# A change to a kernel

A Trainium2 kernel in raw Bass. Each change is traced through the code before it is run; then its result is given, and at the end why.

## The inputs

The reference program's inputs, by name, type and shape:

~~~text
x: float32 [4, 1024, 256]
ctx_1024: float32 [4, 77, 256]
g_xattn: float32 [1]
g_ffn: float32 [1]
L0_xattn_Wq: float32 [256, 256]
L0_xattn_Wk: float32 [256, 256]
L0_xattn_Wv: float32 [256, 256]
L0_xattn_Wo: float32 [256, 256]
L0_xattn_bq: float32 [256]
L0_xattn_bk: float32 [256]
L0_xattn_bv: float32 [256]
L0_xattn_bo: float32 [256]
L0_ffn_Wg: float32 [256, 8]
L0_ffn_W1: float32 [8, 256, 512]
L0_ffn_W2: float32 [8, 512, 256]
~~~

## The kernel

This version passes the check below. Parts that the changes do not touch are left out, as marked.

~~~python
from contextlib import ExitStack
import numpy as np
import concourse.bass as bass
from concourse import mybir
F32 = mybir.dt.float32
F32R = mybir.dt.float32r
BF16 = mybir.dt.bfloat16
I32 = mybir.dt.int32
ALU = mybir.AluOpType
ACT = mybir.ActivationFunctionType
AX = mybir.AxisListType
P = 128
B, S, D = 4, 1024, 256
KEYS = 77
HEADS, DH = 16, 16
E, H = 8, 512
EPS = 1e-5
LOW = -3e38
N = B * S
NT = N // P
DC = D // P
HC = H // P
UNITS = 2 * NT
UH = HEADS // 2
QH = UH // 2
HALF = P // 2
LONG = 64
SHORT = KEYS - LONG
PITCH = 16
HP = 78
MAIN = QH * LONG
KW = MAIN + UH * PITCH
CHUNKS = UH // 2
KC = CHUNKS + 1
VW = DH + 1
GT = 2
NG = NT // GT
GPB = NG // B
CHOICES = 2
NJ = (CHOICES * N + E * (P - 1)) // P
TPE = N // P
SIZES = [4] * 7 + [2, 2]
GROUPS = [(sum(SIZES[:i]), n) for i, n in enumerate(SIZES)]
RMAX = max(SIZES)
NB = E * TPE
BC = NB // P
YB = 6
YS = 4
FULL_AT = 16
STARTS = [0, CHOICES * FULL_AT - E, NJ]
JW = max(STARTS[1], STARTS[2] - STARTS[1])
TABLE = [47, 75]
TABLE_READ = [53, 80]
TABLE_USE = [56, 82]
FFN = UNITS
XBUF = 5
XG = 6
RL = 4
HW = 512
# ... lines 60 to 88 left out
def build(nc, x, ctx_in, g_xattn, g_ffn, wq, wk, wv, wo, bq, bk, bv, bo, wg, w1, w2, consts, out):
    _, at = constants()
    xn2_dram = nc.dram_tensor("xn2_scratch", (N, D), F32).ap()
    list_dram = nc.dram_tensor("list_scratch", (E * N, 2), F32).ap()
    x1_dram = nc.dram_tensor("x1_scratch", (N, D), F32).ap()
    y_dram = nc.dram_tensor("y_scratch", ((CHOICES * TPE + 2) * P, D), F32).ap()
# ... lines 95 to 102 left out
    with ctx:
        def sem(name):
            return ctx.enter_context(nc.semaphore(name))
        def place(stack, name, shape, dt=F32):
            return stack.enter_context(nc.sbuf_tensor(name, shape, dt))
        cst = place(ctx, "cst", [P, at["heads"][0]])
        C = lambda name: cst[:, at[name][0]:at[name][1]]
# ... lines 110 to 124 left out
        scale = place(ctx, "scale", [P, RMAX])
# ... lines 126 to 132 left out
        EW = DC * H
# ... lines 134 to 163 left out
        expert_at = place(ctx, "expert_at", [1, NJ], I32)
        block_at = place(ctx, "block_at", [JW, 1], I32)
        lists = place(ctx, "lists", [P, P, 2])
        with ExitStack() as middle:
            khi0 = place(middle, "khi0", [P, DC, KW], F32R)
            klo0 = place(middle, "klo0", [P, DC, KW], F32R)
            long0 = place(middle, "long0", [P, 2, CHUNKS, 2 * VW])
            short0 = place(middle, "short0", [P, 2, UH * VW])
            gap = place(middle, "gap", [P, 3 * HC * D - 2 * DC * KW - 2 * CHUNKS * 2 * VW - 2 * UH * VW])
            xn = place(middle, "xn", [P, GT, D])
            gap2 = place(middle, "gap2", [P, HC * D - GT * D])
            wqhi = place(middle, "wqhi", [P, DC, D], F32R)
            wqlo = place(middle, "wqlo", [P, DC, D], F32R)
            xnThi = place(middle, "xnThi", [P, DC, GT * P], F32R)
            xnTlo = place(middle, "xnTlo", [P, DC, GT * P], F32R)
            qhi0 = place(middle, "qhi0", [P, DC, GT * P], F32R)
            qlo0 = place(middle, "qlo0", [P, DC, GT * P], F32R)
            qhi1 = place(middle, "qhi1", [P, DC, GT * P], F32R)
            qlo1 = place(middle, "qlo1", [P, DC, GT * P], F32R)
        w2lo = place(ctx, "w2lo", [P, E * HC * D], F32R)
        xg = [place(ctx, f"xg{i}", [P, D]) for i in range(XG)]
        with ExitStack() as a:
            khi1 = place(a, "khi1", [P, DC, KW], F32R)
            klo1 = place(a, "klo1", [P, DC, KW], F32R)
            probT = [place(a, f"probT{i}", [P, KC, GT * P]) for i in range(2)]
            wohi = place(a, "wohi", [P, DC, D], F32R)
            wolo = place(a, "wolo", [P, DC, D], F32R)
            long1 = place(a, "long1", [P, 2, CHUNKS, 2 * VW])
            short1 = place(a, "short1", [P, 2, UH * VW])
            heads = place(a, "heads", [P, KW], F32R)
            top = [[place(a, f"top{i}{j}", [P, P]) for j in range(GT)] for i in range(2)]
            topT = place(a, "topT", [P, GT * P], F32R)
            xs = [place(a, f"xs{i}", [P, GT, D]) for i in range(XBUF)]
            wg_sb = place(a, "wg_sb", [P, DC, E])
            bo_sb = place(a, "bo_sb", [P, D])
            bq_sb = place(a, "bq_sb", [P, DC])
            bk_sb = place(a, "bk_sb", [P, DC])
            attn = place(a, "attn", [P, GT, D])
            attnThi = place(a, "attnThi", [P, DC, GT * P], F32R)
            attnTlo = place(a, "attnTlo", [P, DC, GT * P], F32R)
            xn2 = place(a, "xn2", [P, GT, D])
            xn2T = place(a, "xn2T", [P, DC, GT * P])
            recip = place(a, "recip", [P, GT * UH])
            st1 = place(a, "st1", [P, GT, 6])
            mv1 = place(a, "mv1", [P, GT, 2])
            ve1 = place(a, "ve1", [P, GT])
            rs1 = place(a, "rs1", [P, GT])
            nr1 = place(a, "nr1", [P, GT])
            st2 = place(a, "st2", [P, GT, 6])
            mv2 = place(a, "mv2", [P, GT, 2])
            ve2 = place(a, "ve2", [P, GT])
            rs2 = place(a, "rs2", [P, GT])
            nr2 = place(a, "nr2", [P, GT])
            exponent = place(a, "exponent", [P, GT])
        khi, klo, qhi, qlo = [khi0, khi1], [klo0, klo1], [qhi0, qhi1], [qlo0, qlo1]
        v_long, v_short = [long0, long1], [short0, short1]
        xgThi = [place(ctx, f"xgThi{i}", [P, DC, P], F32R) for i in range(2)]
        xgTlo = [place(ctx, f"xgTlo{i}", [P, DC, P], F32R) for i in range(2)]
        hrelu = place(ctx, "hrelu", [P, H])
        hsq = [place(ctx, f"hsq{i}", [P, H]) for i in range(2)]
# ... lines 224 to 228 left out
        pair = [ctx.enter_context(nc.psum_tensor(f"pair{i}", [P, 2, HW], F32)) for i in range(4)]
        bank = [pair[i // 2][:, i % 2, :] for i in range(8)]
# ... lines 231 to 236 left out
        d_raw = [sem(f"d_raw{i}") for i in range(2)]
        v_w2lo, a_w2hi = sem("v_w2lo"), sem("a_w2hi")
        p_init, p_xb, p_wlo = (sem("p_" + n) for n in ("init", "xb", "wlo"))
        p_kblock, p_klo, p_wqo, v_bo, v_bvw, v_ctxT, t_bo, a_wq, a_wo, d_heads, a_heads = (
            sem(n) for n in ("p_kblock", "p_klo", "p_wqo", "v_bo", "v_bvw", "v_ctxT", "t_bo", "a_wq", "a_wo", "d_heads",
                             "a_heads"))
        p_own, p_nr1, p_nr2, p_copies = (sem("p_" + n) for n in ("own", "nr1", "nr2", "copies"))
        a_xn, a_xn2 = (sem("a_" + n) for n in ("xn", "xn2"))
        v_bn1, v_bn2, v_max, v_recip, v_ones, v_xnT, v_q = (
            sem("v_" + n) for n in ("bn1", "bn2", "max", "recip", "ones", "xnT", "q"))
        t_ctx, t_k, t_v = (sem("t_" + n) for n in ("ctx", "k", "v"))
        t_xnT, t_q, t_max, t_top, t_score, t_pv, t_attnT, t_wo, t_xn2T, t_logit = (
            sem("t_" + n) for n in ("xnT", "q", "max", "top", "score", "pv", "attnT", "wo", "xn2T", "logit"))
        a_tanh, a_ctxT, a_kT, a_khi = (sem("a_" + n) for n in ("tanh", "ctxT", "kT", "khi"))
        a_xnT, a_q, a_top, a_exp, a_attnT, a_xn2T, a_whi = (
            sem("a_" + n) for n in ("xnT", "q", "top", "exp", "attnT", "xn2T", "whi"))
        v_init, v_kblock, v_klo, v_vals, v_var1, v_attn, v_attnT = (
            sem("v_" + n) for n in ("init", "kblock", "klo", "vals", "var1", "attn", "attnT"))
# ... lines 255 to 270 left out
        SLOTS = range(-7, TABLE_USE[1] + 2)
        UB = UNITS // B
        EARLY, LATE = SLOTS[0] + 1, -3
        def group_at(s, lag):
            g, off = divmod(s - lag, 2 * GT)
            return g if not off and 0 <= g < NG else None
# ... lines 277 to 287 left out
        logit_group = lambda s: group_at(s, 10)
        def half_at(s, lag):
            v, odd = divmod(s - lag, GT)
            return v if not odd and 0 <= v < UNITS // GT else None
        def unit(u):
            return u if 0 <= u < UNITS else None
# ... lines 294 to 297 left out
        def unit_parts(u):
            v, i = divmod(u, GT)
            g, c = divmod(v, 2)
            return v, i, g, c
        def route_at(s, lag):
            for r, (t0, n) in enumerate(GROUPS):
                if s == 2 * (t0 + n - 1) + 9 + lag:
                    return r
# ... lines 306 to 321 left out
        def sum_after(t):
            t0, n = next(g for g in GROUPS if g[0] <= t < sum(g))
            return min(NJ, max(STARTS[1] + E, CHOICES * (t0 + n) + E - 1))
        def plan_sums():
            at_tile = {}
            for t in range(NT):
                j = max(sum_after(t) + 4, max(at_tile) + 1 if at_tile else 0)
                at_tile[j] = t
            return at_tile
        sum_at = plan_sums()
        def y_load_at(t):
            free = [j + 1 for j in sum_at if sum_at[j] == t - YB]
            return max([sum_after(t) + 3] + free)
        def table_at(s, lag):
            for ph in range(2):
                if s == TABLE[ph] + lag:
                    return ph
        table_read = lambda s: TABLE_READ.index(s) if s in TABLE_READ else None
        table_use = lambda s: TABLE_USE.index(s) if s in TABLE_USE else None
        ffn_at = lambda s: s - FFN - 3 if s >= FFN else None
        FFN_REST = range(ffn_at(SLOTS[-1]) + 1, NJ + 2)
        def w2_piece(s, lag):
            k, odd = divmod(s - UNITS + 15 - lag, 2)
            return k if not odd and 0 <= k < E else None
        def value_step(s):
            for b in range(B):
                at_slots = [-2, 0] if b == 0 else [UB * b - 10, UB * b - 6]
                if s in at_slots:
                    return 2 * b + at_slots.index(s)
        def key_step(s):
            for b in range(B):
                for c in range(DC):
                    if s == (c - 5 if b == 0 else UB * b - 12 + 4 * c):
                        return b, c
        def key_split(s):
            step = key_step(s)
            if step and step[0] == 0:
                return step
            step = key_step(s - 1)
            return step if step and step[0] else None
        def weight_piece(s):
            return s // 5 if s % 5 == 2 and 0 <= s // 5 < E else None
        def shared_steps(s):
            steps = (("xn2T", xn2T_group(s)), ("xnT", xnT_group(s)), ("top", top_half(s)), ("q", q_group(s)),
                     ("count", count_group(s)), ("block", table_at(s, 3)), ("lists", table_use(s)), ("value", value_step(s)),
                     ("logit", logit_group(s)), ("attnT", attnT_group(s)), ("wo", wo_group(s)))
            return [step for step in steps if step[1] is not None]
# ... lines 369 to 376 left out
        def route_plan(s):
            plan = []
            for lag in reversed(range(len(route_steps))):
                r = route_at(s, lag)
                if r is not None:
                    plan += [name and (name, r) for name in route_steps[lag] if r or name != "opened"]
            return plan
        route_order = [step for s in SLOTS for step in route_plan(s) if step]
        routed_at = {step: n + 2 for n, step in enumerate(route_order)}
        ROUTED = 1 + len(route_order)
        x1_stores = [len(range(i, NG, XBUF)) for i in range(XBUF)]
        def part_of(w, e):
            return w[:, e * EW:(e + 1) * EW]
        def key_block(b, c):
            k = kT[:, c, b * KEYS:(b + 1) * KEYS]
            return ((kblock[:, 0:MAIN].rearrange("p (h k) -> p h k", k=LONG),
                     k[:, 0:LONG].unsqueeze(1).broadcast_to([P, QH, LONG]), C("own4").unsqueeze(2).broadcast_to([P, QH, LONG])),
                    (kblock[:, MAIN:KW].rearrange("p (h k) -> p h k", k=PITCH)[:, :, 0:SHORT],
                     k[:, LONG:KEYS].unsqueeze(1).broadcast_to([P, UH, SHORT]), C("own8").unsqueeze(2).broadcast_to([P, UH, SHORT])))
        def ctx_copies(c):
            return ctxT[:, c, :, :], bank[c][:, 0:B * KEYS].rearrange("p (b k) -> p b k", k=KEYS)
        block = ctx.enter_context(nc.Block())
        @block.sync
        def _(sp):
            sp.dma_start(cst[:, :], consts[:, 0:at["heads"][0]]).then_inc(d_const, 16)
            sp.dma_start(wk_sb[:, :, :], wk.rearrange("(c p) n -> p c n", p=P)).then_inc(d_wk, 16)
            def load_x(g):
                if g >= XBUF:
                    sp.wait_ge(d_x1[g % XBUF], 16 * (g // XBUF))
                    sp.wait_ge(a_xn2, g - XBUF + 1)
                sp.dma_start(xs[g % XBUF][:, :, :], x_rows[:, GT * g:GT * g + GT, :]).then_inc(d_x[g % XBUF], 16)
# ... lines 408 to 410 left out
            for c in range(DC):
                sp.dma_start(bq_sb[:, c:c + 1], bq[c * P:(c + 1) * P].unsqueeze(1)).then_inc(d_bq, 16)
            load_x(1)
            sp.dma_start(wo_sb[:, :, :], wo.rearrange("(c p) n -> p c n", p=P)).then_inc(d_wo, 16)
            sp.dma_start(wg_sb[:, :, :], wg.rearrange("(c p) n -> p c n", p=P)).then_inc(d_wo, 16)
            sp.dma_start(heads_sb[:, :], consts[:, at["heads"][0]:at["fill"][0]]).then_inc(d_heads, 16)
            for g in range(2, XBUF):
                load_x(g)
            def load_w1(k):
                if k >= 2:
                    sp.wait_ge(p_wlo, k - 1)
                sp.dma_start(raw[k % 2][:, :].rearrange("p (c n) -> p c n", c=DC),
                             w1[k].rearrange("(c p) n -> p c n", p=P)).then_inc(d_raw[k % 2], 16)
# ... lines 424 to 427 left out
            def load_w2(k):
                if k < 2:
                    sp.wait_ge(p_wlo, E - 1 + k)
                else:
                    sp.wait_ge(v_w2lo, k - 1)
                sp.dma_start(raw[k % 2][:, :].rearrange("p (c n) -> p c n", c=HC),
                             w2[k].rearrange("(c p) n -> p c n", p=P)).then_inc(d_raw[k % 2], 16)
# ... lines 435 to 456 left out
            def load_x1(t):
                if t >= YB:
                    sp.wait_ge(d_out[t % YB], 16 * (t // YB))
                sp.dma_start(x1s[t % YB][:, :], x1_rows[:, t, :]).then_inc(d_x1s[t % YB], 16)
            def load_y(t):
                for i in range(2):
                    sp.wait_ge(d_y[i], 16 * len(range(i, sum_after(t), 2)))
                if t >= YB:
                    sp.wait_ge(v_sum, CHOICES * (t - YB + 1))
                sp.dma_start(ys[t % YB][:, :, :], y_rows[:, t, :, :]).then_inc(d_ys[t % YB], 16)
            def store_sum(t):
                sp.wait_ge(v_sum, CHOICES * (t + 1))
                sp.dma_start(out_rows[:, t, :], x1s[t % YB][:, :]).then_inc(d_out[t % YB], 16)
            sp.wait_ge(v_logit, NG)
            for t in range(YB):
                load_x1(t)
# ... lines 473 to 479 left out
                        load_y(t)
            for i in range(YB):
                sp.wait_ge(d_out[i], 16 * len(range(i, NT, YB)))
        @block.gpsimd
        def _(pool):
            pool.memset(counters[:, 1, :], 1.0).then_inc(p_init, 1)
            pool.memset(exponent[:, :], -0.5).then_inc(p_init, 1)
            for c in range(DC):
                pool.dma_start(bk_sb[:, c:c + 1], bk[c * P:(c + 1) * P].unsqueeze(1)).then_inc(d_bk, 16)
            for c in range(DC):
                pool.dma_start(bv_sb[:, c:c + 1], bv[c * P:(c + 1) * P].unsqueeze(1)).then_inc(d_bv, 16)
            for pair_ in top:
                for tile in pair_:
                    pool.memset(tile[:, :], 0.0).then_inc(p_init, 1)
            pool.memset(ctx_short[:, :, :, :, :], 0.0).then_inc(p_init, 1)
            pool.wait_ge(p_init, 2)
            own = [0]
            def link(ins):
                own[0] += 1
                ins.then_inc(p_own, 1)
                pool.wait_ge(p_own, own[0])
            def scales(mv, ve, rs, nr, done):
                n = ve.shape[1]
                link(pool.tensor_scalar(ve, mv[:, :, 1], EPS, None, ALU.add))
                link(pool.tensor_tensor(rs, ve, exponent[:, 0:n], ALU.pow))
                for i in range(n):
                    ins = pool.tensor_scalar(nr[:, i:i + 1], mv[:, i, 0:1], rs[:, i:i + 1], -1.0, ALU.mult, ALU.mult)
                ins.then_inc(done, 1)
            def gather(i):
                if i >= XG:
                    pool.wait_ge(t_xgT, i - XG + 1)
                pool.wait_ge(v_gather, 1 + (i >= STARTS[1]))
                pool.indirect_dma_start(xg[i % XG][:, :], None, xn2_dram[0:P * (FULL_AT if i < STARTS[1] else NT), :],
                                        bass.IndirectOffsetOnAxis(ap=gather_at[:, i:i + 1], axis=0)).then_inc(d_xg[i % XG], 16)
            def ffn(j):
                i = j + 2 + XG
                if XG - 1 <= i < NJ:
                    if i == STARTS[1]:
                        pool.wait_ge(d_xn2, 16 * NG)
                    gather(i)
                i = j - 2
# ... lines 521 to 526 left out
            for s in SLOTS:
                if s > FFN:
                    ffn(ffn_at(s))
                g = norm2_stats(s)
                if g is not None:
                    pool.wait_ge(v_var2, g + 1)
                    pool.wait_ge(a_xn2, g)
                    scales(mv2[:, :, :], ve2[:, :], rs2[:, :], nr2[:, :], p_nr2)
                g = norm1_stats(s)
                if g is not None:
                    pool.wait_ge(v_var1, g + 1)
                    pool.wait_ge(a_xn, g)
                    scales(mv1[:, :, :], ve1[:, :], rs1[:, :], nr1[:, :], p_nr1)
                step = key_split(s)
# ... lines 541 to 548 left out
                if step and step[0]:
# ... lines 550 to 552 left out
                    for out_, k, own_ in key_block(b, c):
                        ins = pool.tensor_tensor(out_, k, own_, ALU.mult)
                    ins.then_inc(p_kblock, 1)
                if s == EARLY:
                    pool.wait_ge(p_init, 7)
                    pool.wait_ge(a_ctxT, 1)
                    pool.wait_ge(v_ctxT, 1)
                    for c in range(DC):
                        pool.tensor_copy(ctx_long[:, c, :, :, :],
                                         ctxT[:, c, :, 0:LONG].unsqueeze(2).broadcast_to([P, B, P // LONG, LONG]))
                        pool.tensor_copy(ctx_short[:, c, :, :, 0:SHORT],
                                         ctxT[:, c, :, LONG:KEYS].unsqueeze(2).broadcast_to([P, B, P // PITCH, SHORT])
                                         ).then_inc(p_copies, 1)
                    pool.wait_ge(a_wq, 1)
                    pool.tensor_tensor(wqlo[:, :, :], wq_sb[:, :, :], wqhi[:, :, :].bitcast(F32), ALU.subtract).then_inc(p_wqo, 1)
# ... lines 568 to 605 left out
        def _(act):
# ... lines 607 to 644 left out
            for s in SLOTS:
# ... lines 646 to 660 left out
                if g is not None:
                    act.wait_ge(t_xnT, g + 1)
                    act.wait_ge(t_q, g)
                    act.activation(xnThi[:, :, :].rearrange("p c n -> p (c n)"), shared_place["xnT", g],
                                   ACT.Copy).then_inc(a_xnT, 1)
                g = q_group(s)
                if g is not None:
                    act.wait_ge(t_q, g + 1)
                    if g >= 2:
                        act.wait_ge(t_score, 2 * (g - 1))
                    for c in range(DC):
                        ins = act.activation(qhi[g % 2][:, c, :], shared_place["q", g][:, c * GT * P:(c + 1) * GT * P],
                                             ACT.Identity, bias=bq_sb[:, c:c + 1])
                    ins.then_inc(a_q, 1)
                v = top_half(s)
                if v is not None:
                    act.wait_ge(t_top, v + 1)
                    act.wait_ge(t_score, v)
                    act.activation(topT[:, :], shared_place["top", v][:, 0:GT * P], ACT.Copy, scale=-1.0).then_inc(a_top, 1)
                g = norm2_apply(s)
                if g is not None:
                    act.wait_ge(p_nr2, g + 1)
                    act.wait_ge(d_xn2, 16 * g)
                    act.wait_ge(t_xn2T, g)
                    for i in range(GT):
                        ins = act.activation(xn2[:, i, :], xs[g % XBUF][:, i, :], ACT.Identity,
                                             bias=nr2[:, i:i + 1], scale=rs2[:, i:i + 1])
                    ins.then_inc(a_xn2, 1)
                g = norm1_apply(s)
                if g is not None:
                    act.wait_ge(p_nr1, g + 1)
                    act.wait_ge(d_x[g % XBUF], 16 * (g // XBUF + 1))
                    act.wait_ge(t_xnT, g)
                    for i in range(GT):
                        ins = act.activation(xn[:, i, :], xs[g % XBUF][:, i, :], ACT.Identity,
                                             bias=nr1[:, i:i + 1], scale=rs1[:, i:i + 1])
                    ins.then_inc(a_xn, 1)
                v = score_half(s)
                if v is not None:
                    act.wait_ge(t_score, v + 1)
                    if v >= 2:
                        act.wait_ge(t_pv, v - 1)
                    act.activation(probT[v % 2][:, 0:CHUNKS, :].rearrange("p n q -> p (n q)"),
                                   pair[1][:, :, :].rearrange("p j n -> p (j n)"), ACT.Exp, scale=DH ** -0.5)
                    act.activation(probT[v % 2][:, CHUNKS, :], bank[4][:, 0:GT * P], ACT.Exp,
                                   scale=DH ** -0.5).then_inc(a_exp, 1)
                step = key_split(s)
                if step:
                    b, c = step
                    n = DC * b + c
                    if b:
# ... lines 712 to 715 left out
                if s == EARLY:
                    act.wait_ge(d_bk, 16 * DC)
                    for c in range(DC):
                        act.wait_ge(t_k, c + 1)
                        act.activation(kT[:, c, :], bank[2 + c][:, 0:B * KEYS], ACT.Identity,
                                       bias=bk_sb[:, c:c + 1]).then_inc(a_kT, 1)
                    act.wait_ge(d_wo, 32)
                    act.activation(wohi[:, :, :], wo_sb[:, :, :], ACT.Copy).then_inc(a_wo, 1)
                    act.wait_ge(d_heads, 16)
                    act.activation(heads[:, :], heads_sb[:, :], ACT.Copy).then_inc(a_heads, 1)
                    act.wait_ge(d_gate, 32)
                    act.activation(tg[:, :], gates[:, :], ACT.Tanh).then_inc(a_tanh, 1)
                r = route_at(s, 2)
                if r is not None:
                    n = GROUPS[r][1]
                    act.wait_ge(v_route, routed_at["part", r])
                    act.activation(share[r % 2][:, 0:n, :], share[r % 2][:, 0:n, :], ACT.Exp).then_inc(a_share, 1)
                k = weight_piece(s)
                if k is not None:
# ... lines 735 to 751 left out
        def _(pe):
            def three_pass(dst, hi_l, lo_l, hi_r, lo_r, n):
                passes = [(l, r) for l, r in ((hi_l, hi_r), (hi_l, lo_r), (lo_l, hi_r))]
                for k in range(n):
                    for i, (l, r) in enumerate(passes):
                        mm = pe.matmul(dst, l(k), r(k), start=(k == 0 and i == 0), stop=(k == n - 1 and i == 2))
                return mm
# ... lines 759 to 780 left out
            def take_shared():
                if shared_n[0] >= 2:
                    what, n = shared_order[shared_n[0] - 2]
                    if what == "count":
                        pe.wait_ge(v_route, routed_at["count", n])
                    else:
                        pe.wait_ge(drained_by[what], n + 1)
                shared_n[0] += 1
            weights_at = [None] * NJ
            def ffn(j):
# ... lines 791 to 825 left out
                if 0 <= i < NJ:
# ... lines 827 to 834 left out
                    mm.then_inc(t_y, 1)
            def row_tiles(dst, stationary, moving, start, stop):
                for j in range(2):
                    rows_ = slice(j * HALF, (j + 1) * HALF)
                    mm = pe.matmul(dst(j), stationary[rows_], moving[rows_], start=start, stop=stop)
                return mm
            for s in SLOTS:
# ... lines 842 to 853 left out
                if g is not None:
                    take_shared()
                    pe.wait_ge(a_xn, g + 1)
                    for c in range(DC):
                        for i in range(GT):
                            mm = pe.transpose(shared_place["xnT", g][:, (c * GT + i) * P:(c * GT + i + 1) * P],
                                              xn[:, i, c * P:(c + 1) * P], ident)
                    mm.then_inc(t_xnT, 1)
                v = score_half(s)
                if v is not None:
# ... lines 864 to 871 left out
                        if b == 0:
                            pe.wait_ge(v_klo, c + 1)
                        else:
                            pe.wait_ge(p_klo, DC * (b - 1) + c + 1)
                    passes = ((khi[b % 2][:, c, :], qhi[g % 2][:, c, :]), (khi[b % 2][:, c, :], qlo[g % 2][:, c, :]),
                              (klo[b % 2][:, c, :], qhi[g % 2][:, c, :]), (heads[:, :], topT[:, :]))
                    for n in range(2):
                        for i, (k, q) in enumerate(passes):
                            row_tiles(lambda j: pair[1][:, j, n * GT * P:(n + 1) * GT * P], k[:, n * P:(n + 1) * P], q,
                                      i == 0, i == 3)
                    for i, (k, q) in enumerate(passes):
                        mm = pe.matmul(bank[4][:, 0:GT * P], k[:, MAIN:KW], q, start=(i == 0), stop=(i == 3))
                    mm.then_inc(t_score, 1)
                v = top_half(s)
                if v is not None:
                    take_shared()
                    pe.wait_ge(v_max, GT * (v + 1))
                    for i in range(GT):
# ... lines 890 to 924 left out
                if v is not None:
# ... lines 926 to 929 left out
                    if v % (2 * GPB) == 0:
                        pe.wait_ge(v_vals, 2 * (b + 1))
                        pe.wait_ge(v_ones, 1)
                    for i in range(GT):
                        dst = bank[5][:, i * UH * VW:(i + 1) * UH * VW]
                        for n in range(CHUNKS):
                            pe.matmul(dst[:, 2 * n * VW:2 * (n + 1) * VW], probT[v % 2][:, n, i * P:(i + 1) * P],
                                      v_long[b % 2][:, c, n, :], start=(n == 0), stop=False)
                        mm = pe.matmul(dst, probT[v % 2][:, CHUNKS, i * P:(i + 1) * P], v_short[b % 2][:, c, :],
                                       start=False, stop=True)
                    mm.then_inc(t_pv, 1)
                r = count_group(s)
                if r is not None:
                    n = GROUPS[r][1]
                    take_shared()
                    pe.wait_ge(v_route, routed_at["both", r])
                    if r == 0:
                        pe.wait_ge(v_counters, 1)
                        pe.wait_ge(p_init, 1)
                    dst = shared_place["count", r][:, 0:(n + 1) * E].rearrange("p (t e) -> p t e", e=E)
                    pe.matmul(dst[:, 0:n, :], counters[:, 0, :], both[:, 0:n, :], start=True, stop=(n == 1))
# ... lines 951 to 980 left out
                if n is not None:
                    b, part = divmod(n, 2)
                    take_shared()
                    pe.wait_ge(p_copies, 2)
                    keys = (ctx_long, ctx_short)[part]
                    for d in range(DC):
# ... lines 987 to 1023 left out
        def _(dve):
            own = [0]
            def link(ins):
                own[0] += 1
                ins.then_inc(v_own, 1)
                dve.wait_ge(v_own, own[0])
# ... lines 1030 to 1096 left out
            dve.tensor_copy(counters[:, 0, :], C("before")).then_inc(v_counters, 1)
# ... lines 1098 to 1100 left out
            def sum_rows(t):
                x1 = x1s[t % YB][:, :]
                dve.wait_ge(d_ys[t % YB], 16 * (t // YB + 1))
                dve.wait_ge(d_x1s[t % YB], 16 * (t // YB + 1))
                for k in range(CHOICES):
                    dve.wait_ge(v_sum, CHOICES * t + k)
                    dve.tensor_tensor(x1, x1, ys[t % YB][:, k, :], ALU.add).then_inc(v_sum, 1)
            def ffn(j):
# ... lines 1109 to 1114 left out
                if 0 <= i < NJ:
                    dve.wait_ge(a_relu, i + 1)
                    if i >= 2:
                        dve.wait_ge(t_hT, i - 1)
                    dve.tensor_tensor(hsq[i % 2][:, :], bank[i % 2][:, :], hrelu[:, :], ALU.mult).then_inc(v_hsq, 1)
                i = j + 3
                if i < NJ:
# ... lines 1122 to 1127 left out
            for s in SLOTS:
                if s > FFN:
                    ffn(ffn_at(s))
                if s == EARLY:
                    dve.wait_ge(d_bv, 16 * DC)
                    dve.tensor_copy(bv_wide[:, :, :], bv_sb[:, :].unsqueeze(2).broadcast_to([P, DC, P])).then_inc(v_bvw, 1)
                    dve.wait_ge(d_bo, 16)
                    dve.wait_ge(t_bo, 1)
                    dve.wait_ge(a_tanh, 1)
                    link(dve.tensor_tensor(bo_sb[:, :], bank[4][:, 0:D], bo_sb[:, :], ALU.add))
                    dve.tensor_scalar(bo_sb[:, :], bo_sb[:, :], tg[:, 0:1], None, ALU.mult).then_inc(v_bo, 1)
                    for i in range(2):
                        dve.tensor_copy(v_long[i][:, :, :, :].rearrange("p c n (w e) -> p (c n) w e", e=VW)[:, :, :, DH],
                                        C("long").unsqueeze(1).broadcast_to([P, 2 * CHUNKS, 2]))
                        ins = dve.tensor_copy(v_short[i][:, :, :].rearrange("p c (h e) -> p c h e", e=VW)[:, :, :, DH],
                                              C("short").unsqueeze(1).broadcast_to([P, 2, UH]))
                    ins.then_inc(v_ones, 1)
                plan = route_plan(s)
                def route_one():
                    if plan and plan[0]:
                        dve.wait_ge(v_route, routed_at[plan[0]] - 1)
                        route_step(*plan[0]).then_inc(v_route, 1)
                    if plan:
                        plan.pop(0)
                def max_step(u):
                    v, i, g, c = unit_parts(u)
                    dve.wait_ge(t_max, u + 1)
                    if v >= 2:
                        dve.wait_ge(t_top, v - 1)
                    if u == 0:
                        dve.wait_ge(p_init, 6)
                    dve.tensor_reduce(top[v % 2][i][:, :].rearrange("p (j h) -> p j h", j=2)[:, :, 0:QH],
                                      pair[0][:, :, 0:QH * HP].rearrange("p j (h k) -> p j h k", k=HP)[:, :, :, 0:KEYS],
                                      AX.X, ALU.max).then_inc(v_max, 1)
                def attn_step(v):
# ... lines 1163 to 1165 left out
                    pv = bank[5][:, 0:GT * UH * VW].rearrange("p (m e) -> p m e", e=VW)
                    dve.reciprocal(recip[:, :], pv[:, :, DH]).then_inc(v_recip, 1)
                    dve.wait_ge(v_recip, v + 1)
                    if c == 0 and g:
                        dve.wait_ge(t_attnT, g)
                    dve.tensor_tensor(attn[:, :, c * P:(c + 1) * P].rearrange("p i (h e) -> p i h e", e=DH),
                                      pv[:, :, 0:DH].rearrange("p (i h) e -> p i h e", i=GT),
                                      recip[:, :].rearrange("p (i h) -> p i h", i=GT).unsqueeze(3).broadcast_to([P, GT, UH, DH]),
                                      ALU.mult).then_inc(v_attn, 1)
                g = attnT_split(s)
                if g is not None:
# ... lines 1177 to 1181 left out
                if g2 is not None:
# ... lines 1183 to 1185 left out
                    dve.scalar_tensor_tensor(out=x1, in0=shared_place["wo", g2], scalar=tg[:, 0:1], in1=x1,
                                             op0=ALU.mult, op1=ALU.add).then_inc(v_x1, 1)
                route_one()
                g = xnT_group(s)
# ... lines 1190 to 1233 left out
                if g is not None:
                    dve.wait_ge(v_bn1, g + 1)
                    for i in range(GT):
                        ins = dve.bn_aggr(mv1[:, i, :], st1[:, i, :])
                    ins.then_inc(v_var1, 1)
                ph = table_at(s, 3)
                if ph is not None:
# ... lines 1241 to 1245 left out
                    if ph == 0:
                        dve.tensor_scalar(taken[:, :], src[:, 2 * P:2 * P + NB], -float(2 ** 20), None, ALU.mult).then_inc(v_taken, 1)
                    dve.tensor_copy(expert_at[:, STARTS[ph]:STARTS[ph + 1]], src[0:1, P:P + n]).then_inc(v_places, 1)
                    dve.tensor_copy(block_at[0:n, :], src[0:n, 0:1]).then_inc(v_block, 1)
                ph = table_use(s)
                if ph is not None:
# ... lines 1252 to 1255 left out
                    dve.tensor_scalar(dump[:, 0:n // 2], src[:, 1:n:2], float(CHOICES * N), float(P), ALU.is_ge,
                                      ALU.mult).then_inc(v_dump, 1)
                    dve.tensor_copy(tile_w[:, js], src[:, P:P + n]).then_inc(v_tile_w, 1)
                    dve.tensor_copy(scatter_at[:, STARTS[ph]:STARTS[ph + 1]:2], src[:, 0:n:2])
                    dve.wait_ge(v_dump, ph + 1)
# ... lines 1261 to 1271 left out
                if n is not None:
                    b, part = divmod(n, 2)
                    dve.wait_ge(t_v, n + 1)
                    if b >= 2 and part == 0:
                        dve.wait_ge(t_pv, UB // GT * (b - 1))
                    src = shared_place["value", n][:, 0:D]
                    if part == 0:
                        out_ = v_long[b % 2][:, :, :, :].rearrange("p c n (w e) -> p (c n) w e", e=VW)[:, :, :, 0:DH]
                        src = src.rearrange("p (m w e) -> p m w e", w=2, e=DH)
                        own_ = C("long").unsqueeze(1).unsqueeze(3).broadcast_to([P, 2 * CHUNKS, 2, DH])
                    else:
                        out_ = v_short[b % 2][:, :, :].rearrange("p c (h e) -> p c h e", e=VW)[:, :, :, 0:DH]
                        src = src.rearrange("p (c h e) -> p c h e", c=2, e=DH)
                        own_ = C("short").unsqueeze(1).unsqueeze(3).broadcast_to([P, 2, UH, DH])
                    dve.tensor_tensor(out_, src, own_, ALU.mult).then_inc(v_vals, 1)
                step = key_step(s)
                if step and step[0] == 0:
                    c = step[1]
                    dve.wait_ge(a_kT, c + 1)
                    dve.wait_ge(v_klo, c)
                    if c == 0:
                        dve.wait_ge(v_init, 1)
                    for out_, k, own_ in key_block(0, c):
                        ins = dve.tensor_tensor(out_, k, own_, ALU.mult)
                    ins.then_inc(v_kblock, 1)
                    dve.wait_ge(a_khi, c + 1)
                    dve.tensor_tensor(klo[0][:, c, :], kblock[:, :], khi[0][:, c, :].bitcast(F32), ALU.subtract).then_inc(v_klo, 1)
# ... lines 1299 to 1324 left out
                if ph is not None:
# ... lines 1326 to 1331 left out
                    dve.tensor_tensor(onehot[:, :, :], spot[:, :].unsqueeze(2).broadcast_to([P, BC, JW]),
                                      C("slot").unsqueeze(1).broadcast_to([P, BC, JW]), ALU.is_equal).then_inc(v_onehot, 1)
                k = w2_piece(s, 1)
                if k is not None:
                    if k == 0:
                        dve.wait_ge(t_pv, UB // GT * (B - 1))
                        dve.wait_ge(p_klo, DC * (B - 1))
                    if k == 3:
                        dve.wait_ge(t_xnT, NG)
                    if k == 4:
                        dve.wait_ge(t_q, NG)
                    if k == 6:
                        dve.wait_ge(t_score, UNITS // GT - 2)
                    if k == 7:
                        dve.wait_ge(t_score, UNITS // GT)
                    dve.wait_ge(a_w2hi, k + 1)
                    dve.tensor_tensor(part_of(w2lo, k), raw[k % 2][:, :], part_of(w2hi, k).bitcast(F32),
                                      ALU.subtract).then_inc(v_w2lo, 1)
                if s == FFN:
                    ffn(ffn_at(s))
# ... lines 1352 to 1356 left out
_INS = ["x", "ctx_1024", "g_xattn", "g_ffn", "L0_xattn_Wq", "L0_xattn_Wk", "L0_xattn_Wv", "L0_xattn_Wo",
        "L0_xattn_bq", "L0_xattn_bk", "L0_xattn_bv", "L0_xattn_bo", "L0_ffn_Wg", "L0_ffn_W1", "L0_ffn_W2"]
def kernel(**inputs):
# ... lines 1360 to 1365 left out
    for name in _INS:
        a = _np.ascontiguousarray(inputs[name])
        arrays[f"in_{name}"] = a
        args.append(nc.dram_tensor(f"in_{name}", a.shape, _mybir.dt.from_np(a.dtype), kind="ExternalInput").ap())
    table = constants()[0]
    arrays["in_constants"] = table
    args.append(nc.dram_tensor("in_constants", table.shape, _mybir.dt.float32, kind="ExternalInput").ap())
    args.append(nc.dram_tensor("out", (B, S, D), _mybir.dt.float32, kind="ExternalOutput").ap())
# ... lines 1374 to 1377 left out
~~~

## The check

Each version is built for the chip and then run in the instruction-level simulator with its race detector on. The run must end, and the outputs must be finite and agree with the reference within bounds. A version can fail by a data race, a semaphore race, a deadlock, NaN or inf, wrong values, a read of memory that it has not written, or a refusal by the build. The simulator fills memory that was never written with NaN and refuses most reads of bytes that still belong to an earlier tile.

## Change 1, to the kernel above

~~~diff
--- before.py
+++ after.py
@@ -167,11 +167,9 @@
         with ExitStack() as middle:
             khi0 = place(middle, "khi0", [P, DC, KW], F32R)
             klo0 = place(middle, "klo0", [P, DC, KW], F32R)
-            long0 = place(middle, "long0", [P, 2, CHUNKS, 2 * VW])
+            long0 = place(middle, "long0", [P, 2, CHUNKS * UH * VW])
             short0 = place(middle, "short0", [P, 2, UH * VW])
-            gap = place(middle, "gap", [P, 3 * HC * D - 2 * DC * KW - 2 * CHUNKS * 2 * VW - 2 * UH * VW])
             xn = place(middle, "xn", [P, GT, D])
-            gap2 = place(middle, "gap2", [P, HC * D - GT * D])
             wqhi = place(middle, "wqhi", [P, DC, D], F32R)
             wqlo = place(middle, "wqlo", [P, DC, D], F32R)
             xnThi = place(middle, "xnThi", [P, DC, GT * P], F32R)
@@ -180,6 +178,16 @@
             qlo0 = place(middle, "qlo0", [P, DC, GT * P], F32R)
             qhi1 = place(middle, "qhi1", [P, DC, GT * P], F32R)
             qlo1 = place(middle, "qlo1", [P, DC, GT * P], F32R)
+            heads = place(middle, "heads", [P, KW], F32R)
+            topT = place(middle, "topT", [P, GT * P], F32R)
+            nr1 = place(middle, "nr1", [P, GT])
+            rs1 = place(middle, "rs1", [P, GT])
+            ve1 = place(middle, "ve1", [P, GT])
+            mv1 = place(middle, "mv1", [P, GT, 2])
+            st1 = place(middle, "st1", [P, GT, 6])
+            recip = place(middle, "recip", [P, GT * UH])
+            bk_sb = place(middle, "bk_sb", [P, DC])
+            bq_sb = place(middle, "bq_sb", [P, DC])
         w2lo = place(ctx, "w2lo", [P, E * HC * D], F32R)
         xg = [place(ctx, f"xg{i}", [P, D]) for i in range(XG)]
         with ExitStack() as a:
@@ -188,33 +196,21 @@
             probT = [place(a, f"probT{i}", [P, KC, GT * P]) for i in range(2)]
             wohi = place(a, "wohi", [P, DC, D], F32R)
             wolo = place(a, "wolo", [P, DC, D], F32R)
-            long1 = place(a, "long1", [P, 2, CHUNKS, 2 * VW])
+            long1 = place(a, "long1", [P, 2, CHUNKS * UH * VW])
             short1 = place(a, "short1", [P, 2, UH * VW])
-            heads = place(a, "heads", [P, KW], F32R)
             top = [[place(a, f"top{i}{j}", [P, P]) for j in range(GT)] for i in range(2)]
-            topT = place(a, "topT", [P, GT * P], F32R)
             xs = [place(a, f"xs{i}", [P, GT, D]) for i in range(XBUF)]
             wg_sb = place(a, "wg_sb", [P, DC, E])
             bo_sb = place(a, "bo_sb", [P, D])
-            bq_sb = place(a, "bq_sb", [P, DC])
-            bk_sb = place(a, "bk_sb", [P, DC])
             attn = place(a, "attn", [P, GT, D])
             attnThi = place(a, "attnThi", [P, DC, GT * P], F32R)
             attnTlo = place(a, "attnTlo", [P, DC, GT * P], F32R)
             xn2 = place(a, "xn2", [P, GT, D])
             xn2T = place(a, "xn2T", [P, DC, GT * P])
-            recip = place(a, "recip", [P, GT * UH])
-            st1 = place(a, "st1", [P, GT, 6])
-            mv1 = place(a, "mv1", [P, GT, 2])
-            ve1 = place(a, "ve1", [P, GT])
-            rs1 = place(a, "rs1", [P, GT])
-            nr1 = place(a, "nr1", [P, GT])
             st2 = place(a, "st2", [P, GT, 6])
             mv2 = place(a, "mv2", [P, GT, 2])
-            ve2 = place(a, "ve2", [P, GT])
-            rs2 = place(a, "rs2", [P, GT])
-            nr2 = place(a, "nr2", [P, GT])
-            exponent = place(a, "exponent", [P, GT])
+            scales2 = place(a, "scales2", [P, 4, GT])
+            ve2, rs2, nr2, exponent = (scales2[:, i, :] for i in range(4))
         khi, klo, qhi, qlo = [khi0, khi1], [klo0, klo1], [qhi0, qhi1], [qlo0, qlo1]
         v_long, v_short = [long0, long1], [short0, short1]
         xgThi = [place(ctx, f"xgThi{i}", [P, DC, P], F32R) for i in range(2)]
@@ -240,11 +236,12 @@
         p_kblock, p_klo, p_wqo, v_bo, v_bvw, v_ctxT, t_bo, a_wq, a_wo, d_heads, a_heads = (
             sem(n) for n in ("p_kblock", "p_klo", "p_wqo", "v_bo", "v_bvw", "v_ctxT", "t_bo", "a_wq", "a_wo", "d_heads",
                              "a_heads"))
-        p_own, p_nr1, p_nr2, p_copies = (sem("p_" + n) for n in ("own", "nr1", "nr2", "copies"))
+        p_own, p_nr1, p_nr2, p_copies, p_long = (sem("p_" + n) for n in ("own", "nr1", "nr2", "copies", "long"))
         a_xn, a_xn2 = (sem("a_" + n) for n in ("xn", "xn2"))
         v_bn1, v_bn2, v_max, v_recip, v_ones, v_xnT, v_q = (
             sem("v_" + n) for n in ("bn1", "bn2", "max", "recip", "ones", "xnT", "q"))
         t_ctx, t_k, t_v = (sem("t_" + n) for n in ("ctx", "k", "v"))
+        t_short = sem("t_short")
         t_xnT, t_q, t_max, t_top, t_score, t_pv, t_attnT, t_wo, t_xn2T, t_logit = (
             sem("t_" + n) for n in ("xnT", "q", "max", "top", "score", "pv", "attnT", "wo", "xn2T", "logit"))
         a_tanh, a_ctxT, a_kT, a_khi = (sem("a_" + n) for n in ("tanh", "ctxT", "kT", "khi"))
@@ -341,7 +338,7 @@
         ffn_at = lambda s: s - FFN - 3 if s >= FFN else None
         FFN_REST = range(ffn_at(SLOTS[-1]) + 1, NJ + 2)
         def w2_piece(s, lag):
-            k, odd = divmod(s - UNITS + 15 - lag, 2)
+            k, odd = divmod(s - UNITS + 14 - lag, 2)
             return k if not odd and 0 <= k < E else None
         def value_step(s):
             for b in range(B):
@@ -393,6 +390,10 @@
                      k[:, 0:LONG].unsqueeze(1).broadcast_to([P, QH, LONG]), C("own4").unsqueeze(2).broadcast_to([P, QH, LONG])),
                     (kblock[:, MAIN:KW].rearrange("p (h k) -> p h k", k=PITCH)[:, :, 0:SHORT],
                      k[:, LONG:KEYS].unsqueeze(1).broadcast_to([P, UH, SHORT]), C("own8").unsqueeze(2).broadcast_to([P, UH, SHORT])))
+        def long_parts(v):
+            step = (UH + 2) * VW
+            return ((0, CHUNKS - 1, v[:, :, 0:(CHUNKS - 1) * step].rearrange("p c (n m) -> p c n m", m=step)[:, :, :, 0:2 * VW]),
+                    (CHUNKS - 1, CHUNKS, v[:, :, (CHUNKS - 1) * step:].unsqueeze(2)))
         def ctx_copies(c):
             return ctxT[:, c, :, :], bank[c][:, 0:B * KEYS].rearrange("p (b k) -> p b k", k=KEYS)
         block = ctx.enter_context(nc.Block())
@@ -483,11 +484,13 @@
         @block.gpsimd
         def _(pool):
             pool.memset(counters[:, 1, :], 1.0).then_inc(p_init, 1)
-            pool.memset(exponent[:, :], -0.5).then_inc(p_init, 1)
+            pool.memset(exponent, -0.5).then_inc(p_init, 1)
             for c in range(DC):
                 pool.dma_start(bk_sb[:, c:c + 1], bk[c * P:(c + 1) * P].unsqueeze(1)).then_inc(d_bk, 16)
             for c in range(DC):
                 pool.dma_start(bv_sb[:, c:c + 1], bv[c * P:(c + 1) * P].unsqueeze(1)).then_inc(d_bv, 16)
+            for v in v_long:
+                pool.memset(v[:, :, :], 0.0).then_inc(p_long, 1)
             for pair_ in top:
                 for tile in pair_:
                     pool.memset(tile[:, :], 0.0).then_inc(p_init, 1)
@@ -531,7 +534,7 @@
                 if g is not None:
                     pool.wait_ge(v_var2, g + 1)
                     pool.wait_ge(a_xn2, g)
-                    scales(mv2[:, :, :], ve2[:, :], rs2[:, :], nr2[:, :], p_nr2)
+                    scales(mv2[:, :, :], ve2, rs2, nr2, p_nr2)
                 g = norm1_stats(s)
                 if g is not None:
                     pool.wait_ge(v_var1, g + 1)
@@ -697,12 +700,13 @@
                     ins.then_inc(a_xn, 1)
                 v = score_half(s)
                 if v is not None:
-                    act.wait_ge(t_score, v + 1)
+                    act.wait_ge(t_short, v + 1)
                     if v >= 2:
                         act.wait_ge(t_pv, v - 1)
+                    act.activation(probT[v % 2][:, CHUNKS, :], bank[4][:, 0:GT * P], ACT.Exp, scale=DH ** -0.5)
+                    act.wait_ge(t_score, v + 1)
                     act.activation(probT[v % 2][:, 0:CHUNKS, :].rearrange("p n q -> p (n q)"),
-                                   pair[1][:, :, :].rearrange("p j n -> p (j n)"), ACT.Exp, scale=DH ** -0.5)
-                    act.activation(probT[v % 2][:, CHUNKS, :], bank[4][:, 0:GT * P], ACT.Exp,
+                                   pair[1][:, :, :].rearrange("p j n -> p (j n)"), ACT.Exp,
                                    scale=DH ** -0.5).then_inc(a_exp, 1)
                 step = key_split(s)
                 if step:
@@ -875,12 +879,13 @@
                             pe.wait_ge(p_klo, DC * (b - 1) + c + 1)
                     passes = ((khi[b % 2][:, c, :], qhi[g % 2][:, c, :]), (khi[b % 2][:, c, :], qlo[g % 2][:, c, :]),
                               (klo[b % 2][:, c, :], qhi[g % 2][:, c, :]), (heads[:, :], topT[:, :]))
+                    for i, (k, q) in enumerate(passes):
+                        mm = pe.matmul(bank[4][:, 0:GT * P], k[:, MAIN:KW], q, start=(i == 0), stop=(i == 3))
+                    mm.then_inc(t_short, 1)
                     for n in range(2):
                         for i, (k, q) in enumerate(passes):
-                            row_tiles(lambda j: pair[1][:, j, n * GT * P:(n + 1) * GT * P], k[:, n * P:(n + 1) * P], q,
-                                      i == 0, i == 3)
-                    for i, (k, q) in enumerate(passes):
-                        mm = pe.matmul(bank[4][:, 0:GT * P], k[:, MAIN:KW], q, start=(i == 0), stop=(i == 3))
+                            mm = row_tiles(lambda j: pair[1][:, j, n * GT * P:(n + 1) * GT * P], k[:, n * P:(n + 1) * P], q,
+                                           i == 0, i == 3)
                     mm.then_inc(t_score, 1)
                 v = top_half(s)
                 if v is not None:
@@ -933,8 +938,8 @@
                     for i in range(GT):
                         dst = bank[5][:, i * UH * VW:(i + 1) * UH * VW]
                         for n in range(CHUNKS):
-                            pe.matmul(dst[:, 2 * n * VW:2 * (n + 1) * VW], probT[v % 2][:, n, i * P:(i + 1) * P],
-                                      v_long[b % 2][:, c, n, :], start=(n == 0), stop=False)
+                            pe.matmul(dst, probT[v % 2][:, n, i * P:(i + 1) * P],
+                                      v_long[b % 2][:, c, n * UH * VW:(n + 1) * UH * VW], start=(n == 0), stop=False)
                         mm = pe.matmul(dst, probT[v % 2][:, CHUNKS, i * P:(i + 1) * P], v_short[b % 2][:, c, :],
                                        start=False, stop=True)
                     mm.then_inc(t_pv, 1)
@@ -1136,9 +1141,12 @@
                     dve.wait_ge(a_tanh, 1)
                     link(dve.tensor_tensor(bo_sb[:, :], bank[4][:, 0:D], bo_sb[:, :], ALU.add))
                     dve.tensor_scalar(bo_sb[:, :], bo_sb[:, :], tg[:, 0:1], None, ALU.mult).then_inc(v_bo, 1)
+                    dve.wait_ge(p_long, 2)
                     for i in range(2):
-                        dve.tensor_copy(v_long[i][:, :, :, :].rearrange("p c n (w e) -> p (c n) w e", e=VW)[:, :, :, DH],
-                                        C("long").unsqueeze(1).broadcast_to([P, 2 * CHUNKS, 2]))
+                        for n0, n1, part in long_parts(v_long[i]):
+                            for c in range(2):
+                                dve.tensor_copy(part[:, c, :, :].rearrange("p n (w e) -> p n w e", e=VW)[:, :, :, DH],
+                                                C("long").unsqueeze(1).broadcast_to([P, n1 - n0, 2]))
                         ins = dve.tensor_copy(v_short[i][:, :, :].rearrange("p c (h e) -> p c h e", e=VW)[:, :, :, DH],
                                               C("short").unsqueeze(1).broadcast_to([P, 2, UH]))
                     ins.then_inc(v_ones, 1)
@@ -1276,14 +1284,18 @@
                         dve.wait_ge(t_pv, UB // GT * (b - 1))
                     src = shared_place["value", n][:, 0:D]
                     if part == 0:
-                        out_ = v_long[b % 2][:, :, :, :].rearrange("p c n (w e) -> p (c n) w e", e=VW)[:, :, :, 0:DH]
-                        src = src.rearrange("p (m w e) -> p m w e", w=2, e=DH)
-                        own_ = C("long").unsqueeze(1).unsqueeze(3).broadcast_to([P, 2 * CHUNKS, 2, DH])
+                        src = src.rearrange("p (c n w e) -> p c n w e", c=2, w=2, e=DH)
+                        for n0, n1, out_ in long_parts(v_long[b % 2]):
+                            for c in range(2):
+                                ins = dve.tensor_tensor(
+                                    out_[:, c, :, :].rearrange("p n (w e) -> p n w e", e=VW)[:, :, :, 0:DH], src[:, c, n0:n1, :, :],
+                                    C("long").unsqueeze(1).unsqueeze(3).broadcast_to([P, n1 - n0, 2, DH]), ALU.mult)
+                        ins.then_inc(v_vals, 1)
                     else:
                         out_ = v_short[b % 2][:, :, :].rearrange("p c (h e) -> p c h e", e=VW)[:, :, :, 0:DH]
                         src = src.rearrange("p (c h e) -> p c h e", c=2, e=DH)
                         own_ = C("short").unsqueeze(1).unsqueeze(3).broadcast_to([P, 2, UH, DH])
-                    dve.tensor_tensor(out_, src, own_, ALU.mult).then_inc(v_vals, 1)
+                        dve.tensor_tensor(out_, src, own_, ALU.mult).then_inc(v_vals, 1)
                 step = key_step(s)
                 if step and step[0] == 0:
                     c = step[1]
@@ -1336,13 +1348,13 @@
                     if k == 0:
                         dve.wait_ge(t_pv, UB // GT * (B - 1))
                         dve.wait_ge(p_klo, DC * (B - 1))
+                    if k == 2:
+                        dve.wait_ge(t_xnT, NG)
                     if k == 3:
-                        dve.wait_ge(t_xnT, NG)
-                    if k == 4:
                         dve.wait_ge(t_q, NG)
+                    if k == 5:
+                        dve.wait_ge(t_score, UNITS // GT - 2)
                     if k == 6:
-                        dve.wait_ge(t_score, UNITS // GT - 2)
-                    if k == 7:
                         dve.wait_ge(t_score, UNITS // GT)
                     dve.wait_ge(a_w2hi, k + 1)
                     dve.tensor_tensor(part_of(w2lo, k), raw[k % 2][:, :], part_of(w2hi, k).bitcast(F32),
~~~

### Trace

1. Hunks in the diff's order.
 - `long0` and `long1` become `[P, 2, CHUNKS * UH * VW]`. `gap` and `gap2` go.
 - `heads`, `topT`, `nr1`, `rs1`, `ve1`, `mv1`, `st1`, `recip`, `bk_sb`, `bq_sb` move from `a` to `middle`. `ve2`, `rs2`, `nr2`, `exponent` become slices of `scales2`.
 - New semaphores `p_long` and `t_short`.
 - `w2_piece` uses 14 for 15. New helper `long_parts`.
 - Pool: memsets of `v_long`, 2D slices passed to `scales`.
 - ACT: the short exp comes first, on `t_short`.
 - PE: bank 4 scores first, then the row tiles. The PV matmuls now cover all of `dst`.
 - DVE: the ones and the values go through `long_parts`. The `w2_piece` waits move down one `k`.

2. Does the `long_parts` view hit the right columns? VW = 17, UH = 8, CHUNKS = 4, so a row is 4*136 = 544. PE reads chunk n at 136n to 136n+136, and within it heads 2n and 2n+1 sit at 34n. The start is therefore 170n: 0, 170, 340, 510. `step = (UH + 2) * VW` = 170, so the slice 0:510 gives the first three and 510:544 is exactly 34 wide. Values: 256 = 2*4*2*16 matches `"p (c n w e)"`. The `[:, :, :, DH]` column gets `C("long")`. The columns fit.

3. Who writes the remaining zeros? `pool.memset(v[:, :, :], 0.0).then_inc(p_long, 1)` runs twice, and DVE has `dve.wait_ge(p_long, 2)` at EARLY = -6, before its writes. The first value step is at s = -2, later on DVE. PE waits for `v_vals` and `v_ones`. `v_vals` rises only on the last of four tensor_tensors, and that queue is FIFO. `p_init` still reaches 1+1+4+1 = 7, the value waited for.

4. PV accumulation: `start=(n == 0)` now covers all 136 columns of `dst`, and n = 1..3 and the short product add. By the Trainium skill's PSUM page a first_mm clears the bits of the whole bank over the written quadrants. For i = 1 that clears bits of i = 0's finished group only, so its data stays. Width 136 fits one bank. This is sound.

5. Score order: bank 4 gets four passes, then `t_short`; pair[1] (banks 2 and 3) follows, then `t_score`. ACT reads bank 4 after `t_short >= v + 1` while PE writes banks 2 and 3, so the banks differ. `a_exp` is on the second activation, after both reads. `t_score` is last, so its users (topT, qhi) still see every read finished. The last row tile carries the increment, and the TensorE page says matmuls complete in program order. The `probT` wait on `t_pv` precedes both writes. The PE waits partly left out stand before the printed `klo` waits, hence before both groups.

6. Layout of `middle`, in fp32 words, without padding: khi0 0, klo0 768, long0 1536, short0 2624, xn 2896, wqhi 3408, wqlo 3920, xnThi 4432, xnTlo 4944, qhi0 5456, qlo0 5968, qhi1 6480, qlo1 6992, heads 7504, topT 7888, nr1 8144, rs1 8146, ve1 8148, mv1 8150, st1 8154, recip 8166, bk_sb 8182, bq_sb 8184, end 8186. `w2lo` has E*HC*D = 8192 words over the same base, with `xg[0]` right after it.

7. Pieces of 1024 words against their waits.
 - k = 0, 1: khi0, klo0, part of long0; `t_pv >= 24` ends batch 2, and `p_klo >= 6` ends the split.
 - k = 2 (2048 to 3072) takes long0, short0 and part of xn; `t_xnT >= NG`.
 - k = 3, 4: xn, wqhi, wqlo, xnThi, xnTlo; `t_q >= NG`.
 - k = 5 (5120 to 6144): xnTlo, qhi0, qlo0; `t_score >= 30` ends group 14.
 - k = 6: qlo0, qhi1, qlo1; `t_score >= 32`.
 - k = 7 (7168 to 8192): qlo1, heads, topT (32 scores cover them), nr1 to st1 (`t_xnT` covers them), bk_sb, bq_sb (the group 15 scores follow its last read), and recip.

8. recip in piece 7: what orders it? Its users are `dve.reciprocal(recip[:, :], ...)` and the tensor_tensor ending in `.then_inc(v_attn, 1)`, in attn_step(v), v up to 31. Attn 31 needs `t_pv` 32, which needs `a_exp` 32, which needs `t_score` 32. Piece 7 waits only for `a_w2hi >= 8` and, from k = 6, for `t_score >= 32`. Neither follows PV 31 or attn_step(31). Slot of k = 7: s - 64 + 14 - 1 = 14, so s = 65. Before the change recip lay in `a`, outside `w2lo`, so no wait on `v_attn` or `v_recip` was needed here; none is added.

9. Could program order on DVE be enough? The slot of attn_step(31) is in unseen lines. If it is after s = 65, the reciprocal overwrites finished w2lo words, a write after a write with nothing between. If it is at or before s = 65, piece 7 overwrites recip behind the tensor_tensor that reads it, with no visible wait on `v_attn`. The VectorE page warns that its drain does not make same-engine dependences safe without a semaphore; the case it measures is a read after a write. The code itself guards such a reuse on this engine: `dve.wait_ge(v_klo, c)` stands before kblock is rewritten. A wait inside the unseen lines, or a later DVE wait in between, might happen to cover it.

10. What if small tensors are padded? The packing of four 8-byte tensors into `scales2` would save nothing without padding. With 32-byte slots the tail is nr1 8144, rs1 8152, ve1 8160, mv1 8168, st1 8176 to 8192, recip 8192, bk_sb 8208, bq_sb 8216, end 8224. Then recip, bk_sb and bq_sb lie on `xg[0]`. gather(0) itself waits for `v_gather >= 1`, whose table use is at slot 56, with attention halves still running. The DMA would write recip while DVE uses it. The allocator's rounding is not printed, so this is an alternative; in both layouts recip shares bytes with a buffer lacking a visible guard.

11. Deadlock at k = 6: DVE at s = 63 now waits for `t_score >= 32`; before, the same wait stood at s = 64. It closes a cycle only if score 31 needs a later DVE step. Half 31 needs `v_max` 64, and max_step comes earlier in the DVE slot body than w2_piece. The lags are left out, so no cycle is shown.

12. The region after `a`: long1 grows by 816 words while heads, topT and the small tensors leave, so xs moves by 176 words. xgThi, xgTlo and hrelu still cover khi1 and klo1, and hsq lies in probT[0]. The later FFN buffers and their waits are left out; no fault can be shown. The total grows by a few hundred bytes, and no sum can be formed.

13. Weighing: values, PSUM and handshakes hold. The weak point is recip, moved under w2lo piece 7 (or `xg[0]` with padding) without an ordering wait on attn_step(31). A race report is the likeliest outcome; the remaining hope of a pass rests on unseen waits that order recip's last use.

Verdict before the run: it fails with a data race (chance of passing: 40 in 100).

### Result

The version failed with a data race.

~~~text
RaceCondition: Single-core race (core 0)
WRITE(recip) without proper synchronization with prior op WRITE(xg0) that updates d_xg0 to 16, but this WRITE only waited on d_xg0 >= 0. The prior op is SDMA packets on SWDGE queue 0 (qPoolDynamic) engines 0,1,2,3,4,5,6,7,8,9,10,11,12,13,14,15 (#48 on engine 0).
Prior Instruction I-1091 :  PL DMACopy out=[dt.float32@xg0_set:[[256, 128], [1, 256]]] in=[dt.float32@xn2_scratch_set:[[256, 2048], [1, 256]], dt.int32@gather_at_set:[[71, 128], [1, 1]], R[Pool_last_index_1089]] queue=qPoolDynamic mode=Copy oob_is_err=True cce_op=AluOpType.bypass single_packet=False ant_dge_precooked=False  update:S[d_xg0]+=16
Current Instruction I-12619 : DVE Reciprocal wait:S[v_attn]>=29 out=[dt.float32@recip_set:[[16, 128], [1, 16]]] in=[dt.float32@pair2_set+528:[[1024, 128], [17, 16]]]  update:S[v_recip]++1
~~~

## Trying a fix

Step 10 found it. I-1091, the gather on `qPoolDynamic`, writes `xg0`; I-12619, the reciprocal waiting for `v_attn` 29, writes `recip` with `d_xg0` unwaited. The padded layout also pushes `bk_sb` and `bq_sb` past `w2lo`. `recip` outlives both buffers and needs `a`.

~~~diff
--- before.py
+++ after.py
@@ -181,12 +181,8 @@
             heads = place(middle, "heads", [P, KW], F32R)
             topT = place(middle, "topT", [P, GT * P], F32R)
-            nr1 = place(middle, "nr1", [P, GT])
-            rs1 = place(middle, "rs1", [P, GT])
-            ve1 = place(middle, "ve1", [P, GT])
+            scales1 = place(middle, "scales1", [P, 5, GT])
+            nr1, rs1, ve1, bk_sb, bq_sb = (scales1[:, i, :] for i in range(5))
             mv1 = place(middle, "mv1", [P, GT, 2])
             st1 = place(middle, "st1", [P, GT, 6])
-            recip = place(middle, "recip", [P, GT * UH])
-            bk_sb = place(middle, "bk_sb", [P, DC])
-            bq_sb = place(middle, "bq_sb", [P, DC])
         w2lo = place(ctx, "w2lo", [P, E * HC * D], F32R)
         xg = [place(ctx, f"xg{i}", [P, D]) for i in range(XG)]
@@ -208,4 +204,5 @@
             xn2 = place(a, "xn2", [P, GT, D])
             xn2T = place(a, "xn2T", [P, DC, GT * P])
+            recip = place(a, "recip", [P, GT * UH])
             st2 = place(a, "st2", [P, GT, 6])
             mv2 = place(a, "mv2", [P, GT, 2])
~~~

With 32-byte slots `scales1` takes words 8144 to 8160, `mv1` ends at 8168 and `st1` at 8184, below 8192, so `middle` no longer reaches `xg0`. The waits for `t_xnT` and `t_score` cover these tensors before piece 7. `recip` leaves both buffers. The new risk is 64 more bytes in `a`, whose total is not printed; the left-out FFN buffers and the earlier `t_score` wait could also hide a second fault. A pass is likelier than not. Chance of passing: 74 in 100.

The patched version passed the check.

The run shows that `a` still fits, and it reports no race between `recip` and `xg0`. No message named `bk_sb` or `bq_sb`; their places on `xg0` follow from the 32-byte slots. It was not run on a chip. The patch cures the fault at the cost of keeping `recip` out of `middle`, 64 bytes more in `a`. No run tested the packing into `scales1` alone. "`recip` outlives both buffers" is false: `w2lo` and `xg0` are used on in the FFN; the reported reciprocal comes after the first gather into `xg0`. That `recip` "needs `a`" is not shown either: it needs bytes that no other buffer uses unordered with it, and `a` is one such place.

## Why change 1 failed

The rule, from the message: a write must be ordered after an earlier DMA write of the same bytes, here by a wait of its own or through other waits. The Trainium skill's DMA page makes the full semaphore count the proof that the data has landed. Before the change `recip` lay in `a`, off `xg[0]`, so no such wait was needed.

On a chip. With nothing ordering the two writes, gathered rows or reciprocals may be overwritten.

The trace in hindsight. The forecast of a data race was right, but its leading cause, piece 7 of `w2lo`, was not the reported one; step 10 had the right one as an alternative. It rested on unprinted rounding.

False: step 6's premise, "without padding". Its sums are right for that premise, but the reported overlap with `xg0` excludes "recip 8166"; 32-byte slots give 8192, and the places from "rs1 8146" to "end 8186" move as in step 10. Step 7, "bk_sb", "bq_sb" and "recip" in piece 7: under those slots they lie in `xg[0]`. Steps 8 and 9, which reason from recip in piece 7, and step 13, "moved under w2lo piece 7": the same error; of step 13's two places only the bracketed one, `xg[0]` with padding, held.

The patched version does not test the question of steps 8 and 9, whether unseen lines would order `recip` before piece 7: it keeps `recip` in `a`. Step 11's doubted cycle did not appear in the patched version.

To carry over. When small tensors are moved into a region that another buffer must exactly cover, add their sizes with per-tensor padding, and see which buffer any overflow lands on and whether the first write into that buffer, by a DMA or an engine, is ordered after their last use.
